# A change to a kernel

A Trainium2 kernel in Tile. Each change is traced through the code before it is run; then its result is given, and at the end why.

## The inputs

From the reference program:

~~~python
kernel_name = 'mk_gnn_resnorm_d4_gnn_r16_1344f4'
~~~

The reference program's inputs, by name, type and shape:

~~~text
x: float32 [3125, 128]
src: int32 [53125]
dst: int32 [53125]
edge_attr_32: float32 [53125, 32]
edge_attr_32_n2: float32 [53125, 32]
edge_type_16: int32 [53125]
edge_type_8: int32 [53125]
L0_gnn_W1: float32 [4, 128, 128]
L0_gnn_b1: float32 [4, 128]
L0_gnn_W2: float32 [4, 128, 128]
L0_gnn_b2: float32 [4, 128]
L1_gnn_W: float32 [8, 128, 128]
L1_gnn_root: float32 [128, 128]
L1_gnn_bias: float32 [128]
L2_gnn_weight: float32 [8, 128, 128]
L2_gnn_comp: float32 [16, 8]
L2_gnn_attn_w1: float32 [320, 128]
L2_gnn_attn_b1: float32 [128]
L2_gnn_attn_w2: float32 [128, 1]
L2_gnn_attn_b2: float32 [1]
L2_gnn_update: float32 [128, 128]
L3_gnn_W: float32 [8, 128, 128]
L3_gnn_bias_term: float32 [8, 128]
L3_gnn_gate_weight: float32 [8, 128, 1]
L3_gnn_gate_bias: float32 [8, 1]
L3_gnn_loop_weight: float32 [128, 128]
~~~

## The kernel

This version passes the check below. Parts that the changes do not touch are left out, as marked.

~~~python
import math
from contextlib import ExitStack
import concourse.bass as bass
import concourse.tile as tile
from concourse import mybir
from concourse._compat import with_exitstack
from concourse.masks import make_identity
F32 = mybir.dt.float32
BF16 = mybir.dt.bfloat16
I32 = mybir.dt.int32
AF = mybir.ActivationFunctionType
OP = mybir.AluOpType
AX = mybir.AxisListType
PE = mybir.EngineType.PE
P = 128
N = 3125
D = 128
E = 53125
NB = (N + P - 1) // P
NP = NB * P
TAIL = N - (NB - 1) * P
BANK = 512
BPB = BANK // P
NCH = (NB + BPB - 1) // BPB
EP = 125
EC = E // EP
NT = (E + NB * (P - 1)) // P
NT = (NT + 7) // 8 * 8
REC = 4
GRP = 8
RB = 2 * BANK
EPS = 1e-5
W = 16
WA = 12
TE = (E + P - 1) // P
FULL = TE - 1
LASTN = E - FULL * P
QR = TE // 4
F16 = mybir.dt.float16
# ... lines 40 to 45 stand in the diff
LINE = N - 9 - 8 * E // P
LATE = [16, 20, 24, 28, 32, 36]
PADDST = 4095
@with_exitstack
def any_order(ctx: ExitStack, tc: tile.TileContext, a: dict, out: bass.AP):
    nc = tc.nc
    R8 = a["L1_gnn_W"].shape[0]
    R16, NBASE = a["L2_gnn_comp"].shape
    NL = a["L0_gnn_W1"].shape[0]
    DE = a["edge_attr_32"].shape[1]
    const = ctx.enter_context(tc.tile_pool(name="const", bufs=1))
    dram = ctx.enter_context(tc.tile_pool(name="dram", bufs=1, space=bass.MemoryType.DRAM))
    psum = ctx.enter_context(tc.tile_pool(name="psum", bufs=1, space=bass.MemoryType.PSUM))
# ... lines 59 to 62 left out
    xtab = [dram.tile([NP, D], F32, name=f"xtab{l}") for l in range(NL)]
# ... lines 64 to 66 left out
    ident = const.tile([P, P], F32, name="ident")
    make_identity(nc, ident)
    iota_row = const.tile([P, P], F32, name="iota_row")
    nc.gpsimd.iota(iota_row, pattern=[[1, P]], base=0, channel_multiplier=0,
                   allow_small_or_imprecise_dtypes=True)
    iota_p = const.tile([P, 1], F32, name="iota_p")
    nc.gpsimd.iota(iota_p, pattern=[[0, 1]], base=0, channel_multiplier=1,
                   allow_small_or_imprecise_dtypes=True)
# ... lines 75 to 78 left out
    eps = const.tile([P, 1], F32, name="eps")
# ... lines 80 to 83 left out
    srcI = const.tile([P, NT], I32, name="srcI")
# ... lines 85 to 95 left out
    def row(ap, n):
        return bass.AP(tensor=ap.tensor, offset=ap.offset, ap=[[0, P], [1, n]])
    with tc.tile_pool(name="bins", bufs=1) as bp:
        raw = {}
        for n_, eng in (("dst", nc.sync), ("src", nc.scalar), ("edge_type_8", nc.sync), ("edge_type_16", nc.scalar)):
# ... lines 101 to 112 left out
        nc.vector.tensor_scalar(blkI, raw["dst"], 7, None, op0=OP.arith_shift_right)
        blk = bp.tile([EP, EC], F32, name="blk")
        nc.vector.tensor_copy(blk, blkI)
        dstf = bp.tile([EP, EC], F32, name="dstf")
        nc.vector.tensor_copy(dstf, raw["dst"])
        nc.vector.tensor_copy(meta[:, :, 0], raw["src"])
# ... lines 119 to 127 left out
        cnt = bp.tile([EP, NB], F32, name="cnt")
        nc.vector.tensor_copy(cnt, rank[:, :, EC - 1])
        before = bp.tile([P, P], F32, name="before")
        nc.vector.tensor_scalar(before, iota_row, iota_p, None, op0=OP.is_gt)
# ... lines 132 to 141 left out
        base = bp.tile([P, NB], F32, name="base")
# ... lines 143 to 155 left out
        nc.vector.scalar_tensor_tensor(rowI, posI, float(NT), tileI, op0=OP.mult, op1=OP.add)
# ... lines 157 to 163 left out
        nc.gpsimd.iota(iota_t, pattern=[[1, NT]], base=0, channel_multiplier=0,
                       allow_small_or_imprecise_dtypes=True)
# ... lines 166 to 171 left out
        W1 = load("W1", [P, NL, D], a["L0_gnn_W1"].rearrange("l i o -> i l o"))
        W2 = load("W2", [P, NL, D], a["L0_gnn_W2"].rearrange("l i o -> i l o"))
# ... lines 174 to 176 left out
        b2 = load("b2", [P, NL * D], row(a["L0_gnn_b2"], NL * D))
        rW = load("rW", [P, R8, D], a["L1_gnn_W"].rearrange("r i o -> i r o"))
        root = load("root", [P, D], a["L1_gnn_root"])
        rbias = load("rbias", [1, D], a["L1_gnn_bias"].rearrange("(a o) -> a o", a=1))
        aw1s = load("aw1s", [P, D], a["L2_gnn_attn_w1"][0:D, :])
        aw1d = load("aw1d", [P, D], a["L2_gnn_attn_w1"][D:2 * D, :])
        aw1e = load("aw1e", [2 * DE, D], a["L2_gnn_attn_w1"][2 * D:2 * D + 2 * DE, :])
        ab1 = load("ab1", [1, D], a["L2_gnn_attn_b1"].rearrange("(a o) -> a o", a=1))
        aw2 = load("aw2", [P, D], row(a["L2_gnn_attn_w2"], D))
        ab2 = load("ab2", [P, 1], row(a["L2_gnn_attn_b2"], 1))
        upd = load("upd", [P, D], a["L2_gnn_update"])
        gW = load("gW", [P, R8, D], a["L3_gnn_W"].rearrange("r i o -> i r o"))
# ... lines 189 to 191 left out
        gloop = load("gloop", [P, D], a["L3_gnn_loop_weight"])
        esrc = load("esrc", [R16, 1], a["src"][0:R16].rearrange("(p o) -> p o", o=1))
        edst = load("edst", [R16, 1], a["dst"][0:R16].rearrange("(p o) -> p o", o=1))
        ea = const.tile([R16, 2 * DE], F32, name="ea")
# ... lines 196 to 205 left out
    gat = ctx.enter_context(tc.tile_pool(name="gat", bufs=8))
    ohp = ctx.enter_context(tc.tile_pool(name="ohp", bufs=6))
    big = ctx.enter_context(tc.tile_pool(name="big", bufs=1))
    wk = ctx.enter_context(tc.tile_pool(name="wk", bufs=2))
    bases = ctx.enter_context(tc.tile_pool(name="bases", bufs=1))
    def blocks(j):
        b0 = j * BPB
# ... lines 213 to 218 left out
        _, v = nc.values_load_multi_w_load_instructions(
            boff[0:1, which, t0:t0 + GRP], engines=[PE], min_val=0, max_val=most,
            skip_runtime_bounds_check_because="a count of at most NB - 1 blocks, times a constant")
        return v
    def gather(dst, table, idx):
        nc.gpsimd.indirect_dma_start(out=dst, out_offset=None, in_=table,
                                     in_offset=bass.IndirectOffsetOnAxis(ap=idx, axis=0))
    def aggregate(table, idx, weight=None, feature_major=False, beside=None):
# ... lines 227 to 230 left out
                xg = gat.tile([P, D], F32, name="xg")
# ... lines 232 to 245 left out
        off = offsets(t0, 1, (NB - 1) * R8)
# ... lines 247 to 250 left out
        off = offsets(t0, 1, (NB - 1) * R8)
# ... lines 252 to 265 left out
    def layer_norm(r, dst, nb):
        s = wk.tile([P, BPB], F32, name="ln_s")
        nc.vector.tensor_reduce(s[:, :nb], r, AX.X, OP.add)
        nc.vector.tensor_scalar(s[:, :nb], s[:, :nb], 1.0 / D, None, op0=OP.mult)
        nc.vector.tensor_tensor(r, r, s[:, :nb].unsqueeze(2).to_broadcast([P, nb, D]), OP.subtract)
        sq = wk.tile([P, BPB, D], F32, name="ln_sq")
        nc.scalar.activation(sq[:, :nb, :], r, AF.Square)
        v = wk.tile([P, BPB], F32, name="ln_v")
        nc.vector.tensor_reduce(v[:, :nb], sq[:, :nb, :], AX.X, OP.add)
        nc.scalar.activation(v[:, :nb], v[:, :nb], AF.Sqrt, bias=eps, scale=1.0 / D)
        nc.vector.reciprocal(v[:, :nb], v[:, :nb])
        nc.vector.tensor_tensor(dst, r, v[:, :nb].unsqueeze(2).to_broadcast([P, nb, D]), OP.mult)
    def transpose_x(j):
        b0, nb = blocks(j)
# ... lines 280 to 283 left out
        b0, nb = blocks(j)
# ... lines 285 to 290 left out
        rows = table.rearrange("(n r) o -> n (r o)", r=w.shape[1])
# ... lines 292 to 298 left out
                to = wk.tile([P, RB], F32, name="to", bufs=2)
# ... lines 300 to 358 left out
        b0, nb = blocks(j)
# ... lines 360 to 366 left out
    ends = []
    for n_, idx in (("xs", esrc), ("xd", edst)):
# ... lines 369 to 387 left out
        b0, nb = blocks(j)
# ... lines 389 to 397 left out
        b0, nb = blocks(j)
# ... lines 399 to 406 left out
    def gated(to, ps):
        nc.vector.tensor_tensor(to, ps, gbias, OP.add)
        pr = wk.tile([P, RB], F32, name="pr", bufs=1)
# ... lines 410 to 421 left out
    for j in range(NCH):
        b0, nb = blocks(j)
        r = residual(j)
        y = wk.tile([P, BPB, D], F32, name="y", bufs=2)
        layer_norm(r[:, :nb], y[:, :nb], nb)
        full = min(nb, NB - 1 - b0)
        if full:
            nc.sync.dma_start(out[b0 * P:(b0 + full) * P, :].rearrange("(b p) d -> p b d", p=P), y[:, :full])
# ... lines 430 to 449 stand in the diff
    identh = keep_.tile([P, P], BF16, name="identh")
    regs = keep_.tile([33, TE], I32, name="regs")
    offs, sto = regs[0:1, :], regs[32:33, :]
    lo, hi = pre["lo"], pre["hi"]
    found = keep_.tile([QR, 1], F32, name="found")
    tmp_ctx = ExitStack()
    tmp = tmp_ctx.enter_context(tc.tile_pool(name="g_tmp", bufs=1, side="right"))
    raw, f = {}, {}
    for n, (name, pad) in enumerate((("dst", PADDST), ("src", 0), ("edge_type_8", 0), ("edge_type_16", 0))):
        eng = (nc.sync, nc.scalar)[n % 2]
# ... lines 460 to 469 left out
    nc.gpsimd.iota(iotah, pattern=[[1, NK]], base=0, channel_multiplier=0, allow_small_or_imprecise_dtypes=True)
    nc.gpsimd.iota(iota, pattern=[[1, 2 * P]], base=0, channel_multiplier=0, allow_small_or_imprecise_dtypes=True)
    at = tmp.tile([1, TE], F32, name="at")
    nc.gpsimd.iota(at, pattern=[[1, TE]], base=0, channel_multiplier=0, allow_small_or_imprecise_dtypes=True)
    line = tmp.tile([1, TE], F32, name="line")
    nc.gpsimd.iota(line, pattern=[[8, TE]], base=LINE, channel_multiplier=0, allow_small_or_imprecise_dtypes=True)
    nc.vector.memset(ones, 1.0)
    def turn(dst, r, copy):
        pt = psum.tile([P, BANK], F32, name="pa", bufs=3)
# ... lines 479 to 482 left out
        f[name] = into if into is not None else tmp.tile([QR, 4, P], F32, name="f_" + name)
# ... lines 484 to 486 left out
    lohi = psum.tile([P, 2, BANK], F32, name="pr", bufs=1)
# ... lines 488 to 490 left out
            nc.tensor.matmul(lohi[0:1, i, k * QR:k * QR + m], f["dst"][:, k, c:c + 1], ident[:QR, :m], start=True, stop=True)
    nc.tensor.matmul(lohi[0:1, 1, TE - 1:TE], f["dst"][:, 3, LASTN - 1:LASTN], ident[:QR, QR - 1:QR], start=True, stop=True)
    fl("src")
    rel = tmp.tile([QR, 4, P], F32, name="rel")
    nc.vector.tensor_tensor(rel, f["dst"], f["dst"][:, :, 0:1].to_broadcast([QR, 4, P]), OP.subtract)
    sbI = tmp.tile([QR, 4, P], I32, name="sbI")
    nc.vector.tensor_scalar(sbI, raw["src"], 7, None, op0=OP.arith_shift_right)
# ... lines 498 to 500 left out
    nc.vector.scalar_tensor_tensor(kb, sb, float(WK), rel, op0=OP.mult, op1=OP.add)
    mod = tmp.tile([QR, 4, P], F32, name="mod")
    nc.vector.scalar_tensor_tensor(mod, sb, -float(P), f["src"], op0=OP.mult, op1=OP.add)
# ... lines 504 to 517 left out
    row = tmp.tile([1, TE], F32, name="row")
# ... lines 519 to 523 left out
    nc.vector.tensor_tensor(same[:, 1:], lo[:, 1:], hi[:, :FULL], OP.is_equal)
    nc.vector.tensor_tensor(row, row, same, OP.mult)
    nc.vector.tensor_scalar(row, row, float(WA), 0.0, op0=OP.add, op1=OP.max)
    nc.vector.tensor_scalar(sto, row, float(WA), None, op0=OP.min)
    def later(i, r):
        t = tmp.tile([P, TE], F32, name="turned", bufs=2)
        turn(t, r, nc.scalar.copy)
        nc.sync.dma_start(keys[:, i, :], t)
# ... lines 532 to 537 stand in the diff
            later(0, rel)
        elif i == 2:
            t8 = fl("edge_type_8", sb)
            later(3, t8)
        elif i == 3:
            nc.vector.scalar_tensor_tensor(mod, rel, float(R8), f["edge_type_8"], op0=OP.mult, op1=OP.add)
            later(1, mod)
        elif i == 4:
# ... lines 546 to 552 left out
    def checks(own):
        first, last = dst0[:, 0, :], dst0[:, 1, :]
# ... lines 555 to 577 left out
        rows = own.tile([1, 1], F32, name="rows")
# ... lines 579 to 584 left out
    xs = []
    def room():
        late_ctx["xs"] = ctx.enter_context(tc.tile_pool(name="g_xs", bufs=1, side="right"))
        late_ctx["wk"] = ctx.enter_context(tc.tile_pool(name="g_wk", bufs=1, side="right"))
        xs.extend(late_ctx["xs"].tile([P, BPB if j < NCH - 1 else NB - BPB * (NCH - 1), 3, D], BF16, name=f"xs{j}")
                  for j in range(NCH))
        nc.vector.memset(xs[NCH - 1], 0.0)
        return late_ctx["wk"]
    def cols(j):
        return j * BANK, min(N, (j + 1) * BANK)
    def values(rowap, engine, bounds):
        _, v = nc.values_load_multi_w_load_instructions(
# ... lines 597 to 609 stand in the diff
    def first_parts(j):
        b0, nb = blocks(j)
        xn = wk.tile([P, BPB, D], F32, name="xn")
# ... lines 613 to 619 stand in the diff
            m = min(P, N - b * P)
# ... lines 621 to 634 stand in the diff
        b0, nb = blocks(j)
        acc = psum.tile([P, BANK], F32, name="acc", bufs=2)
        for s in range(NB):
            for i in range(3):
                nc.tensor.matmul(acc[:, :n], xs[s // BPB][:, s % BPB, i, :], AT[:, s, c0:c1],
                                 start=s == 0 and i == 0, stop=s == NB - 1 and i == 2)
                if (3 * s + i) % 2:
                    yield
        hT = wk.tile([P, BANK], F32, name="hT")
        nc.vector.tensor_copy(hT[:, :n], acc[:, :n])
        yield
        pr = psum.tile([P, 2, BANK], F32, name="pr", bufs=1)
        nc.tensor.matmul(pr[:, 0, :n], W1[l], hT[:, :n], start=True, stop=True)
        yield
        yT = wk.tile([P, BANK], F32, name="yT")
        nc.scalar.activation(yT[:, :n], pr[:, 0, :n], AF.Relu, bias=b1[:, l:l + 1])
        yield
        rows = P if nb > 1 else n
# ... lines 653 to 659 stand in the diff
    sp_ctx = ExitStack()
    def keep(l, j, pr, rows, nb):
        b0 = j * BPB
# ... lines 663 to 669 stand in the diff
        for j in range(NCH):
            b0, nb = blocks(j)
            rows = P if b0 + nb < NB else TAIL
            (nc.sync, nc.scalar)[j % 2].dma_start(xs[j][:rows, :nb], xsd[l][b0 * P:b0 * P + (nb - 1) * P + rows].rearrange(
                "(b p) i d -> p b i d", p=rows))
    with tc.tile_pool(name="g_hot", bufs=4) as hots:
        old = None
        under = []
        for t in range(TE):
            if t % GRP == 0:
                n = min(GRP, TE - t)
                og = values(offs[:, t:t + n], mybir.EngineType.Activation, [low(u) for u in range(t, t + n)])
                sg = values(sto[:, t:t + n], PE, [(0, WA)] * n)
            if t in LATE:
                late(LATE.index(t))
            if t == LATE[-1]:
# ... lines 686 to 697 stand in the diff
            nc.vector.tensor_scalar(ohk, iotah, keyb[:, t:t + 1], None, op0=OP.is_equal)
            ps = psum.tile([P, BANK], F32, name="pa", bufs=3)[:, :NK]
            nc.tensor.matmul(ps, ohs, ohk, start=True, stop=t == 0)
            ps3 = ps.rearrange("p (s w) -> p s w", w=WK)
            if t > 0:
                nc.tensor.matmul(ps3[:, :, 0:1], old[0], old[1].rearrange("p (s w) -> p s w", w=WK)[:, :, bass.ds(sg[t % GRP], 1)],
# ... lines 704 to 709 stand in the diff
            for j in range(NCH):
                if t == last_tile(cols(j)[1]):
                    add_self(j)
                    under.append(dense(0, j, keep))
    with tc.tile_pool(name="g_checks", bufs=1) as own:
        checks(own)
    keep_ctx.close()
    ep = outer.enter_context(tc.tile_pool(name="f_edges", bufs=1))
    edges = ep.tile([P, 4, TE], F32, name="edges")
    nc.scalar.dma_start(edges, keys[:, :, :])
# ... lines 720 to 731 stand in the diff
        rows = P if b0 + nb < NB else TAIL
        xi = last.tile([P, BPB, D], F32, name="xi", bufs=2)
        nc.scalar.dma_start(xi[:rows, :nb, :], a["x"][b0 * P:b0 * P + (nb - 1) * P + rows, :].rearrange(
            "(b p) d -> p b d", p=rows))
        nc.vector.tensor_tensor(xi[:rows, :nb, :], xi[:rows, :nb, :],
                                b2[l][:rows].unsqueeze(1).to_broadcast([rows, nb, D]), OP.add)
        return xi
    last = ctx.enter_context(tc.tile_pool(name="g_last", bufs=1))
    xi = [input_rows(0)]
    def norm(l, j, pr, rows, nb):
        b0 = j * BPB
        if j + 1 < NCH:
# ... lines 744 to 757 stand in the diff
    for k in range(nb):
        nc.vector.bn_stats(st[:, k, :], r[:, k, :])
        nc.vector.bn_aggr(mv[:, k, :], st[:, k, :])
    rs = wk.tile([P, BPB], F32, name="ln_rs", bufs=2)[:rows, :nb]
    nc.scalar.activation(rs, mv[:, :, 1], AF.Sqrt, bias=eps[:rows])
    nc.vector.reciprocal(rs, rs)
    for k in range(nb):
        nc.vector.tensor_scalar(dst[:, k, :], r[:, k, :], mv[:, k, 0:1], rs[:, k:k + 1], op0=OP.subtract, op1=OP.mult)
# ... lines 766 to 773 left out
def in_order(ctx: ExitStack, tc: tile.TileContext, a: dict, out: bass.AP, pre: dict):
    nc = tc.nc
    R8 = a["L1_gnn_W"].shape[0]
    R16, NBASE = a["L2_gnn_comp"].shape
    NL = a["L0_gnn_W1"].shape[0]
    DE = a["edge_attr_32"].shape[1]
    GX = D + R8
    ident, iota, ones, lo = (pre[k] for k in ("ident", "iota", "ones", "lo"))
    dram = ctx.enter_context(tc.tile_pool(name="f_dram", bufs=1, space=bass.MemoryType.DRAM))
    xtab = [dram.tile([NP, D], F32, name=f"fx{l}") for l in range(2)]
    gtab = dram.tile([NP, GX], F32, name="gtab")
# ... lines 785 to 826 stand in the diff
        W2["aw1s"] = load("aw1s", [P, D], a["L2_gnn_attn_w1"][0:D, :])
        W2["aw1d"] = load("aw1d", [P, D], a["L2_gnn_attn_w1"][D:2 * D, :])
        W2["aw1e"] = load("aw1e", [2 * DE, D], a["L2_gnn_attn_w1"][2 * D:2 * D + 2 * DE, :])
        W2["ab1"] = load("ab1", [1, D], a["L2_gnn_attn_b1"].rearrange("(a o) -> a o", a=1))
        W2["aw2"] = load("aw2", [P, D], row(a["L2_gnn_attn_w2"], D))
        W2["ab2"] = load("ab2", [P, 1], row(a["L2_gnn_attn_b2"], 1))
        W2["upd"] = load("upd", [P, D], a["L2_gnn_update"])
        W2["bases"] = load("bases", [P, NBASE, D], a["L2_gnn_weight"].rearrange("b i o -> i b o"))
        W2["gW"] = gW = load("gW", [P, R8, D], a["L3_gnn_W"].rearrange("r i o -> i r o"))
        W2["gb8"] = load("gb8", [R8, D], a["L3_gnn_bias_term"])
        W2["ggb"] = load("ggb", [P, R8], row(a["L3_gnn_gate_bias"], R8))
# ... lines 838 to 847 stand in the diff
        nc.scalar.copy(eaT, pt[:2 * DE, :R16])
# ... lines 849 to 858 stand in the diff
            nc.vector.tensor_reduce(V[:, r:r + 1], gg, AX.X, OP.add)
        nc.vector.tensor_add(gconst, gconst, W2["ggb"])
        rep = W2["rep"] = const.tile([R16, GRP, R16], F32, name="f_rep")
        nc.vector.tensor_copy(rep, ident[:R16, :R16].unsqueeze(1).to_broadcast([R16, GRP, R16]))
        mine = const.tile([GRP, GRP, R16], F32, name="f_mine")
        nc.vector.tensor_copy(mine, ident[:GRP, :GRP].unsqueeze(2).to_broadcast([GRP, GRP, R16]))
        pt = psum.tile([P, P], F32, name="pm", bufs=2)
        nc.tensor.matmul(pt[:, :GRP], mine.rearrange("k q r -> k (q r)"), ident[:GRP, :GRP], start=True, stop=True)
        mask = W2["mask"] = const.tile([P, GRP], F32, name="f_mask")
        nc.scalar.copy(mask, pt[:, :GRP])
        dcol = W2["dcol"] = const.tile([P, W, NBASE], F32, name="f_dcol")
        nc.vector.tensor_copy(dcol, iota[:, :W].unsqueeze(2).to_broadcast([P, W, NBASE]))
    def values(rowap, engine, bounds):
        _, v = nc.values_load_multi_w_load_instructions(
# ... lines 873 to 892 stand in the diff
        nc.tensor.transpose(pt[:, :m], x, ident[:m, :m])
# ... lines 894 to 900 stand in the diff
        b = 0
        def coefficients(t):
            m = min(GRP, TE - t)
            oh = hots(et16, R16, "h16", t)
            pt = psum.tile([P, BANK], F32, name="pr", bufs=1)
            nc.tensor.transpose(pt[:m * R16, :P], oh[:, :m].rearrange("p q r -> p (q r)"), ident)
            ohT = wk.tile([P, P], F32, name="ohT")
            nc.scalar.copy(ohT[:m * R16], pt[:m * R16, :P])
            pc = psum.tile([P, BANK], F32, name="pr", bufs=1)
# ... lines 910 to 914 left out
        for t in range(TE):
# ... lines 916 to 919 left out
            if t % GRP == 0:
                m = min(GRP, TE - t)
                if counted:
                    r8 = hots(et8, R8, "h8" + "ab"[layer == 3], t, cdt)
                    hq = hots(dlq, WQ, "hq" + "ab"[layer == 3], t, cdt)
                else:
                    if t == 0:
                        coefficients(0)
# ... lines 928 to 936 stand in the diff
                nc.vector.tensor_tensor(rg[:, :n], r8[:, t0 % GRP:t0 % GRP + n, :], xg[:, :n, D:GX], OP.mult)
                g = wk.tile([P, 4], F32, name="g")
                nc.vector.tensor_reduce(g[:, :n], rg[:, :n], AX.X, OP.add)
                ready = [(u, xg, rg[:, u % 4, :], g[:, u % 4:u % 4 + 1]) for u in range(t0, t + 1)]
            elif layer == 3:
                ready = []
            else:
                ready = [(t, xg, r8[:, q, :] if counted else None, None)]
            for u, x, r, gate in ready:
# ... lines 946 to 959 left out
                last = u % 4 == 3 or u == TE - 1
# ... lines 961 to 967 left out
                while b < NB and last_tile(min(N, (b + 1) * P)) <= u and (last or not counted):
                    c1 = min(N, (b + 1) * P)
# ... lines 970 to 976 left out
        pb = psum.tile([P, D], F32, name="pm", bufs=2)[:s.shape[2]]
# ... lines 978 to 986 left out
    def finish1(b, blk, s):
        m = s.shape[2]
        xb = rows_of(xtab[0], b)
        pt = psum.tile([P, P], F32, name="pm", bufs=2)
# ... lines 991 to 995 left out
        pb = psum.tile([P, D], F32, name="pm", bufs=2)[:m]
        nc.tensor.matmul(pb, xt, root, start=True, stop=True)
        acc = wk.tile([P, D], F32, name="acc")[:m]
        nc.vector.tensor_tensor(acc, pb, rbias[:m], OP.add)
        for h in range(0, R8, BPB):
            pr = psum.tile([P, BANK], F32, name="pr", bufs=1)[:m]
            for r in range(BPB):
                nc.tensor.matmul(pr[:, r * D:(r + 1) * D], s[:, h + r, :], rW[:, h + r, :], start=True, stop=True)
            for r in range(BPB):
# ... lines 1005 to 1013 stand in the diff
        if t == 120:
            later_weights()
# ... lines 1016 to 1027 stand in the diff
    nc.tensor.matmul(pb[:R16, :D], gT[:, 1, :], W2["aw1d"], start=False, stop=False)
    nc.tensor.matmul(pb[:R16, :D], W2["eaT"], W2["aw1e"], start=False, stop=False)
    nc.tensor.matmul(pb[:R16, :D], ones[0:1, :R16], W2["ab1"], start=False, stop=True)
    eh = const.tile([R16, D], F32, name="f_eh")
    nc.vector.scalar_tensor_tensor(eh, pb[:R16, :D], 0.0, W2["aw2"][:R16, :], op0=OP.max, op1=OP.mult)
# ... lines 1033 to 1037 left out
    pt = psum.tile([P, P], F32, name="pm", bufs=2)
# ... lines 1039 to 1042 left out
    nc.vector.tensor_tensor(bd, W2["mask"].unsqueeze(2).to_broadcast([P, GRP, NBASE]),
                            acr.unsqueeze(1).to_broadcast([P, GRP, NBASE]), OP.mult)
    def finish2(b, blk, s):
        m = s.shape[2]
        xb = rows_of(xtab[1], b)
        xt = turned(xb)
        pd = psum.tile([P, P], F32, name="pm", bufs=2)[:, :m]
        nc.tensor.matmul(pd, ones[:R8, :], cnt[:, blk], start=True, stop=True)
        nc.scalar.copy(cnt[:, blk], zero[:R8].to_broadcast([R8, m]))
# ... lines 1052 to 1058 stand in the diff
        nc.tensor.matmul(pg[:, :R8], xt, W2["V"], start=True, stop=True)
# ... lines 1060 to 1067 stand in the diff
        xt = turned(xb)
        def first(pb):
            nc.tensor.matmul(pb, xt, W2["gloop"], start=True, stop=False)
            nc.tensor.matmul(pb, cnt[:, blk], W2["gb8"], start=False, stop=False)
# ... lines 1072 to 1078 stand in the diff
    pp = ctx.enter_context(tc.tile_pool(name="pre", bufs=1))
    pre = {
        "ident": pp.tile([P, P], F32, name="p_ident"),
        "iota": pp.tile([P, 2 * P], F32, name="p_iota"),
        "ones": pp.tile([P, P], F32, name="p_ones"),
        "lo": pp.tile([1, TE], F32, name="lo"),
        "hi": pp.tile([1, TE], F32, name="hi"),
        "flag": pp.tile([1, 1], I32, name="flag"),
# ... lines 1087 to 1111 left out
~~~

## The check

Each version is built for the chip and then run in the instruction-level simulator with its race detector on. The run must end, and the outputs must be finite and agree with the reference within bounds. A version can fail by a data race, a semaphore race, a deadlock, NaN or inf, wrong values, a read of memory that it has not written, or a refusal by the build. The simulator fills memory that was never written with NaN and refuses most reads of bytes that still belong to an earlier tile. Tile gives a tile its slot at its first write; tiles of one tag take their slots in the order in which the code first writes them, while other ready work may be reordered; a deadlock over slots is found when the kernel is built.

## Change 1, to the kernel above

~~~diff
--- before.py
+++ after.py
@@ -40,6 +40,11 @@
 WK = WA + 1
 NK = NB * WK
 WQ = 40
+B1, B2 = NB - 5, NB - 2
+Z1, Z2 = B1 * P, B2 * P + 1
+EARLY = {1: 16, 2: 16, 3: 20}
+NEAR = max(EARLY.values())
+FROM = {1: B1, 2: B2, 3: B2}
 NR = 8
 DGRP = 16
 DRIFT = 40.0
@@ -430,20 +435,18 @@
         if full < nb:
             nc.sync.dma_start(out[(NB - 1) * P:, :], y[:TAIL, full])
 @with_exitstack
-def gin_layers(ctx: ExitStack, tc: tile.TileContext, a: dict, pre: dict, outer: ExitStack, eps, srcI, xtab):
+def gin_layers(ctx: ExitStack, tc: tile.TileContext, a: dict, pre: dict, outer: ExitStack, eps, idx, xtab, tail, zero_rows, AT, parts, srcrow, prepare, start):
     nc = tc.nc
     NL = a["L0_gnn_W1"].shape[0]
     R8 = a["L1_gnn_W"].shape[0]
     ident, iota, ones, flag = (pre[k] for k in ("ident", "iota", "ones", "flag"))
     dram = ctx.enter_context(tc.tile_pool(name="g_dram", bufs=1, space=bass.MemoryType.DRAM))
     psum = ctx.enter_context(tc.tile_pool(name="g_psum", bufs=1, space=bass.MemoryType.PSUM))
-    big = ctx.enter_context(tc.tile_pool(name="g_big", bufs=1, side="right"))
     keep_ctx = ExitStack()
     keep_ = keep_ctx.enter_context(tc.tile_pool(name="g_keep", bufs=1))
     xsd = [dram.tile([NP, 3, D], BF16, name=f"xsd{l}") for l in range(NL - 1)]
     keys = dram.tile([P, 4, TE], F32, name="keys")
     srcs = dram.tile([P, TE], I32, name="srcs")
-    AT = big.tile([P, NB, N + WA], BF16, name="AT")
     places = keep_.tile([P, 2, TE], F32, name="places")
     srcmod, keyb = places[:, 0, :], places[:, 1, :]
     iotah = keep_.tile([P, NK], F16, name="iotah")
@@ -532,6 +535,10 @@
     turnedI = tmp.tile([P, TE], I32, name="turnedI")
     def late(i):
         if i == 0:
+            rowh = tmp.tile([NEAR // 4, 4 * P], F16, name="rowh")
+            nc.vector.tensor_scalar(rowh, f["src"][:NEAR // 4].rearrange("q k p -> q (k p)"), -float(B1 * P), None, op0=OP.add)
+            nc.sync.dma_start(srcrow.rearrange("(q e) -> q e", q=NEAR // 4), rowh)
+            further(nc, f["src"], f["src"])
             turn(turnedI, f["src"], nc.vector.tensor_copy)
             nc.sync.dma_start(srcs[:, :], turnedI)
         elif i == 1:
@@ -597,13 +604,16 @@
             rowap, engines=[engine], min_val=0, max_val=max(b for _, b in bounds),
             skip_runtime_bounds_check_because="the drift of every tile was checked before this path was taken")
         return [x.with_bounds(min_val=b[0], max_val=b[1]) for x, b in zip(v, bounds)]
-    def split(xn, to, nb, rows=P):
-        for i in range(3):
-            if i < 2:
-                nc.scalar.copy(to[:rows, :nb, i, :], xn[:rows, :nb, :])
-                nc.vector.tensor_tensor(xn[:rows, :nb, :], xn[:rows, :nb, :], to[:rows, :nb, i, :], OP.subtract)
-            else:
-                nc.vector.tensor_copy(to[:rows, :nb, i, :], xn[:rows, :nb, :])
+    def split(xn, to, nb, rows=P, rest=None):
+        x = xn[:rows, :nb, :]
+        for i in range(2):
+            y = x if rest is None else rest[:rows, :nb, :]
+            tc.keep_in_program_order(nc.scalar.copy(to[:rows, :nb, i, :], x))
+            yield
+            tc.keep_in_program_order(nc.vector.tensor_tensor(y, x, to[:rows, :nb, i, :], OP.subtract))
+            x = y
+            yield
+        tc.keep_in_program_order(nc.vector.tensor_copy(to[:rows, :nb, 2, :], x))
     def blocks(j):
         b0 = j * BPB
         return b0, min(BPB, NB - b0)
@@ -613,7 +623,9 @@
         rows = P if b0 + nb < NB else TAIL
         nc.sync.dma_start(xn[:rows, :nb, :], a["x"][b0 * P:b0 * P + (nb - 1) * P + rows, :].rearrange(
             "(b p) d -> p b d", p=rows))
-        split(xn, xs[j], nb, rows)
+        for _ in range(6):
+            yield
+        yield from split(xn, xs[j], nb, rows)
     def add_self(j):
         b0, nb = blocks(j)
         for b in range(b0, b0 + nb):
@@ -621,14 +633,14 @@
             o = AT[:, b, b * P:b * P + m]
             nc.vector.tensor_tensor(o, o, identh[:, :m], OP.add)
     W1, W2, b2 = {}, {}, {}
-    def weights(l):
+    def weights(l, eng):
         W1[l] = wk.tile([P, D], F32, name="W1", bufs=2)
-        nc.scalar.dma_start(W1[l], a["L0_gnn_W1"][l])
+        eng.dma_start(W1[l], a["L0_gnn_W1"][l])
         W2[l] = wk.tile([P, D], F32, name="W2", bufs=2)
-        nc.scalar.dma_start(W2[l], a["L0_gnn_W2"][l])
+        eng.dma_start(W2[l], a["L0_gnn_W2"][l])
         b2[l] = wk.tile([P, D], F32, name="b2", bufs=2)
         ap = a["L0_gnn_b2"][l]
-        nc.scalar.dma_start(b2[l], bass.AP(tensor=ap.tensor, offset=ap.offset, ap=[[0, P], [1, D]]))
+        eng.dma_start(b2[l], bass.AP(tensor=ap.tensor, offset=ap.offset, ap=[[0, P], [1, D]]))
     def dense(l, j, finish):
         c0, c1 = cols(j)
         n = c1 - c0
@@ -653,7 +665,7 @@
         for q in range(nb):
             nc.tensor.matmul(pr[:rows, 1, q * P:(q + 1) * P], yT[:, q * P:q * P + rows], W2[l], start=True, stop=True)
         yield
-        finish(l, j, pr[:rows, 1, :nb * D].rearrange("p (q d) -> p q d", d=D), rows, nb)
+        yield from finish(l, j, pr[:rows, 1, :nb * D].rearrange("p (q d) -> p q d", d=D), rows, nb)
     def run(stages):
         for _ in stages:
             pass
@@ -663,7 +675,8 @@
         xn = wk.tile([P, BPB, D], F32, name="xn")
         nc.vector.tensor_tensor(xn[:rows, :nb, :], pr, b2[l][:rows].unsqueeze(1).to_broadcast([rows, nb, D]), OP.add)
         sp = sp_pool.tile([P, BPB, 3, D], BF16, name="sp")
-        split(xn, sp, nb, rows)
+        yield
+        yield from split(xn, sp, nb, rows)
         nc.sync.dma_start(xsd[l][b0 * P:b0 * P + (nb - 1) * P + rows].rearrange("(b p) i d -> p b i d", p=rows),
                           sp[:rows, :nb])
     def back(l):
@@ -686,12 +699,13 @@
                 wk = room()
                 b1 = wk.tile([P, NL], F32, name="b1")
                 with nc.allow_non_contiguous_dma(reason="a few columns"):
-                    nc.scalar.dma_start(b1, a["L0_gnn_b1"].rearrange("l o -> o l"))
-                weights(0)
-                nc.scalar.dma_start(srcI, srcs[:, :])
+                    nc.sync.dma_start(b1, a["L0_gnn_b1"].rearrange("l o -> o l"))
+                weights(0, nc.sync)
+                zero_rows()
+                tc.keep_in_program_order(nc.scalar.dma_start(idx["all"], srcs[:, :]))
                 sp_pool = sp_ctx.enter_context(tc.tile_pool(name="g_parts", bufs=1, side="right"))
-            if t % 8 == 5 and (t - LATE[-1]) // 8 in range(NCH):
-                first_parts((t - LATE[-1]) // 8)
+            if t > LATE[-1] and (t - LATE[-1]) % 9 == 1 and (t - LATE[-1]) // 9 < NCH:
+                under.append(first_parts((t - LATE[-1]) // 9))
             ohs = hots.tile([P, P], BF16, name="ohs")
             nc.vector.tensor_scalar(ohs, iotah[:, :P], srcmod[:, t:t + 1], None, op0=OP.is_equal)
             ohk = hots.tile([P, NK], BF16, name="ohk", bufs=3)
@@ -704,6 +718,9 @@
                                  start=False, stop=True)
             old = (ohs, ohk)
             nc.scalar.copy(AT[:, :, bass.ds(og[t % GRP], WA)], ps3[:, :, :WA])
+            if t == TE - 1:
+                for layer, z in ((1, Z1), (2, Z2)):
+                    tc.keep_in_program_order(nc.vector.tensor_scalar(idx[layer], idx["all"][:, :NEAR], z, None, op0=OP.min))
             for stages in list(under):
                 if next(stages, "done") == "done":
                     under.remove(stages)
@@ -720,12 +737,12 @@
     for stages in under:
         run(stages)
     for l in range(1, NL - 1):
-        weights(l)
+        weights(l, nc.scalar)
         back(l - 1)
         for j in range(NCH):
             run(dense(l, j, keep))
     l = NL - 1
-    weights(l)
+    weights(l, nc.scalar)
     back(l - 1)
     def input_rows(j):
         b0, nb = blocks(j)
@@ -744,14 +761,44 @@
             xi.append(input_rows(j + 1))
         xn = wk.tile([P, BPB, D], F32, name="xn")
         nc.vector.tensor_tensor(xn[:rows, :nb, :], pr, xi[j][:rows, :nb, :], OP.add)
-        y = last.tile([P, BPB, D], F32, name="y")
-        layer_norm(nc, wk, eps, xn[:rows, :nb, :], y[:rows, :nb, :], rows, nb)
-        nc.sync.dma_start(xtab[b0 * P:b0 * P + (nb - 1) * P + rows, :].rearrange("(b p) d -> p b d", p=rows),
-                          y[:rows, :nb, :])
+        if nb > 1:
+            y = last.tile([P, BPB, D], F32, name="y")
+            layer_norm(nc, wk, eps, xn[:, :nb, :], y[:, :nb, :], P, nb)
+            if b0 < B1:
+                nc.sync.dma_start(xtab[b0 * P:(b0 + nb) * P, :].rearrange("(b p) d -> p b d", p=P), y[:, :nb, :])
+            else:
+                for u, v in ((B1, B2), (B2, NB - 1)):
+                    nc.sync.dma_start(xtab[at_row(u):at_row(u) + (v - u) * P, :].rearrange("(b p) d -> p b d", p=P),
+                                      y[:, u - b0:v - b0, :])
+                rest = last.tile([P, BPB, D], F32, name="rest")
+                beside_last.append(split(y, parts[:, :nb, :, :D], nb, rest=rest))
+        else:
+            layer_norm(nc, wk, eps, xn[:rows, :1, :], tail[:, 0:1, :D], rows, 1)
+            nc.sync.dma_start(xtab[at_row(NB - 1):at_row(NB - 1) + TAIL, :], tail[:, 0, :D])
+            small_parts(nc, parts[:rows, B2 - B1 + 1, :, :D], tail[:, 0, :D], xn[:rows, 0, :])
+        if b0 + nb == B1 - BPB:
+            prepare()
+        if b0 + nb == B1:
+            start()
+        yield
+    beside_last = []
     for j in range(NCH):
-        run(dense(l, j, norm))
+        for k, _ in enumerate(dense(l, j, norm)):
+            if beside_last and k > 3 * NB // 2:
+                next(beside_last[0], None)
+    run(beside_last[0])
     sp_ctx.close()
     return edges
+def at_row(b):
+    return b * P + (b >= B1) + (b >= B2)
+def further(nc, dst, x):
+    nc.vector.scalar_tensor_tensor(dst, x, float(B2 * P), x, op0=OP.is_ge, op1=OP.add)
+    nc.vector.scalar_tensor_tensor(dst, dst, float(B1 * P), dst, op0=OP.is_ge, op1=OP.add)
+def small_parts(nc, to, y, rest):
+    nc.vector.tensor_copy(to[:, 0, :], y)
+    nc.vector.tensor_tensor(rest, y, to[:, 0, :], OP.subtract)
+    nc.vector.tensor_copy(to[:, 1, :], rest)
+    nc.vector.tensor_tensor(to[:, 2, :], rest, to[:, 1, :], OP.subtract)
 def layer_norm(nc, wk, eps, r, dst, rows, nb):
     st = wk.tile([P, BPB, 6], F32, name="ln_st", bufs=2)[:rows, :nb]
     mv = wk.tile([P, BPB, 2], F32, name="ln_mv", bufs=2)[:rows, :nb]
@@ -785,42 +832,103 @@
     own = ctx.enter_context(tc.tile_pool(name="f_own", bufs=1))
     eps = own.tile([P, 1], F32, name="f_eps")
     nc.vector.memset(eps, EPS)
-    srcI = own.tile([P, TE], I32, name="f_srcI")
-    edges = gin_layers(tc, a, pre, ctx, eps, srcI, xtab[0])
+    idx = {n: own.tile([P, w], I32, name=f"f_idx_{n}") for n, w in (("all", TE), (1, NEAR), (2, NEAR))}
+    srcrow = dram.tile([NEAR * P], F16, name="srcrow")
+    width = 2 * (N + WA)
+    words = (NB * width + 63) // 64 * 16
+    arena = ctx.enter_context(tc.tile_pool(name="f_arena", bufs=1, side="right")).tile([P, words], F32, name="arena")
+    AT = arena.bitcast(BF16)[:, :NB * (N + WA)].rearrange("p (s c) -> p s c", s=NB)
+    def view(off, shape, dt):
+        size = math.prod(shape[1:]) * (2 if dt in (BF16, F16) else 4)
+        v = arena[:shape[0], off // 4:(off + size) // 4]
+        if dt != F32:
+            v = v.bitcast(dt)
+        names = "abc"[:len(shape) - 1]
+        return v.rearrange(f"p ({' '.join(names)}) -> p {' '.join(names)}", **{n: k for n, k in zip(names, shape[1:])})
+    def in_row(s, off=0):
+        return (s * width + 63) // 64 * 64 + off
+    QUAD = 4 * GX * 4
+    ring = [view(in_row(s, k * QUAD), [P, 4, GX], F32) for s in range(3) for k in range(2)]
+    sources = view(in_row(3), [P, 16 * P], F16), view(in_row(5), [P, (NEAR - 16) * P], F16)
+    parts = view(in_row(4), [P, NB - B1, 3, GX], BF16)
+    first_hots = [view(in_row(16 + i), [P, EARLY[1] * P], BF16) for i in range(NB - B1)]
+    SUMS = (4 * words - (N + W) * NR * 4) // 64 * 64
+    spots = {"cnt": in_row(5, 2 * (NEAR - 16) * P)}
+    spots["rW"] = spots["cnt"] + 4 * NP
+    spots["gW"] = spots["rW"] + 4 * R8 * D
+    spots["ring"] = spots["gW"] + 4 * R8 * D
+    ring += [view(o, [P, 4, GX], F32) for o in (spots["ring"], in_row(3, 2 * 16 * P), in_row(4, 2 * 3 * GX * (NB - B1)) // 64 * 64 + 64)]
+    assert spots["ring"] + QUAD <= SUMS
+    for i, name in enumerate(("root", "rbias", "aw1s", "aw1d", "aw2", "upd", "gloop")):
+        spots[name] = in_row(i // 3, 2 * QUAD + i % 3 * 4 * D)
+    pcol = own.tile([P, NB - B1], F32, name="f_pcol")
+    nc.gpsimd.iota(pcol, pattern=[[P, NB - B1]], base=0, channel_multiplier=1, allow_small_or_imprecise_dtypes=True)
+    quad_count = [0]
+    tail = own.tile([TAIL, 2, GX], F32, name="f_tail")
+    nc.vector.memset(tail[0:1, 0, :], 0.0)
+    def zero_rows():
+        for table, n in ((xtab[0], D), (xtab[1], D), (gtab, GX)):
+            for z in (Z1, Z2):
+                tc.keep_in_program_order(nc.sync.dma_start(table[z:z + 1, :], tail[0:1, 0, :n]))
+    def gather(dst, table, idx):
+        nc.gpsimd.indirect_dma_start(out=dst, out_offset=None, in_=table,
+                                     in_offset=bass.IndirectOffsetOnAxis(ap=idx, axis=0))
+    def next_quad():
+        quad_count[0] += 1
+        return ring[(quad_count[0] - 1) % len(ring)]
+    def first_rows(layer, table, width):
+        quads = []
+        for t in range(EARLY[layer]):
+            if t % 4 == 0:
+                quads.append(next_quad())
+            gather(quads[-1][:, t % 4, :width], table[:(Z1 if layer == 1 else Z2) + 1, :], idx[min(layer, 2)][:, t:t + 1])
+        return quads
+    def prepare():
+        for t, to in ((0, sources[0]), (16, sources[1])):
+            n = to.shape[1]
+            row_ = srcrow[t * P:t * P + n]
+            nc.sync.dma_start(to, bass.AP(tensor=row_.tensor, offset=row_.offset, ap=[[0, P], [1, n]]))
+        for i in range(NB - B1):
+            tc.keep_in_program_order(nc.vector.tensor_scalar(first_hots[i], sources[0], pcol[:, i:i + 1], None, op0=OP.is_equal))
+    quads1 = []
+    edges = gin_layers(tc, a, pre, ctx, eps, idx, xtab[0], tail, zero_rows, AT, parts, srcrow, prepare,
+                       lambda: quads1.extend(first_rows(1, xtab[0], D)))
     dlr, key8, et16, et8 = (edges[:, i, :] for i in range(4))
-    big = ctx.enter_context(tc.tile_pool(name="f_sums", bufs=1, side="right"))
-    gat = ctx.enter_context(tc.tile_pool(name="f_gat", bufs=6, side="right"))
     ohp = ctx.enter_context(tc.tile_pool(name="f_ohp", bufs=6, side="right"))
     const = ctx.enter_context(tc.tile_pool(name="f_const", bufs=1, side="right"))
     wk = ctx.enter_context(tc.tile_pool(name="f_wk", bufs=2, side="right"))
     psum = ctx.enter_context(tc.tile_pool(name="f_psum", bufs=1, space=bass.MemoryType.PSUM))
-    sums = big.tile([P, NP * NR], F32, name="sums")
+    sums = view(SUMS, [P, (N + W) * NR], F32)
     sums3 = sums.rearrange("p (d r) -> p d r", r=NR)
     zero = const.tile([P, 1], F32, name="f_zero")
     nc.vector.memset(zero, 0.0)
-    def clear(b, engine=nc.scalar.copy):
-        engine(sums[:, b * P * NR:(b + 1) * P * NR], zero.to_broadcast([P, P * NR]))
-    clear(0, nc.vector.tensor_copy)
+    def clear(b):
+        c1 = (b + 1) * P if b < NB - 1 else N + W
+        tc.keep_in_program_order(nc.scalar.copy(sums[:, b * P * NR:c1 * NR], zero.to_broadcast([P, (c1 - b * P) * NR])))
+    clear(0)
+    step = pre["hi"]
+    lo4 = lo.rearrange("o (q k) -> o q k", k=4)
+    nc.vector.tensor_tensor(step.rearrange("o (q k) -> o q k", k=4), lo4, lo4[:, :, 0:1].to_broadcast([1, QR, 4]), OP.subtract)
     offs = const.tile([1, TE], I32, name="f_offs")
     nc.vector.tensor_copy(offs, lo)
-    step = const.tile([1, TE], F32, name="f_step")
-    lo4 = lo.rearrange("o (q k) -> o q k", k=4)
-    nc.vector.tensor_tensor(step.rearrange("o (q k) -> o q k", k=4), lo4, lo4[:, :, 0:1].to_broadcast([1, QR, 4]), OP.subtract)
     pt = psum.tile([P, BANK], F32, name="pr", bufs=1)
     nc.tensor.matmul(pt[:, :TE], ones[0:1, :], step, start=True, stop=True)
     dlq = const.tile([P, TE], F32, name="f_dlq")
     nc.vector.tensor_tensor(dlq, dlr, pt[:, :TE], OP.add)
     def load(name, shape, src):
-        t = const.tile(shape, src.dtype, name="f_" + name)
-        nc.sync.dma_start(t, src)
+        t = view(spots[name], shape, F32) if name in spots else const.tile(shape, src.dtype, name="f_" + name)
+        tc.keep_in_program_order(nc.sync.dma_start(t, src))
         return t
     def row(ap, n):
         return bass.AP(tensor=ap.tensor, offset=ap.offset, ap=[[0, P], [1, n]])
     rW = load("rW", [P, R8, D], a["L1_gnn_W"].rearrange("r i o -> i r o"))
     root = load("root", [P, D], a["L1_gnn_root"])
     rbias = load("rbias", [P, D], row(a["L1_gnn_bias"], D))
-    cnt = const.tile([R8, NP], F32, name="f_cnt")
-    nc.vector.memset(cnt, 0.0)
+    cnt = view(spots["cnt"], [R8, NP], F32)
+    for k in range(1):
+        more = const.tile([P, 4, GX], F32, name=f"f_ring{k}")
+        ring.append(more)
+    tc.keep_in_program_order(nc.scalar.copy(cnt, zero[:R8].to_broadcast([R8, NP])))
     W2 = {}
     def later_weights():
         W2["comp"] = load("comp", [R16, NBASE], a["L2_gnn_comp"])
@@ -838,10 +946,24 @@
         W2["gloop"] = load("gloop", [P, D], a["L3_gnn_loop_weight"])
         W2["ends"] = const.tile([2 * R16, 1], I32, name="f_ends")
         for i, name in enumerate(("src", "dst")):
-            nc.sync.dma_start(W2["ends"][i * R16:(i + 1) * R16, :], a[name][0:R16].rearrange("(p o) -> p o", o=1))
+            tc.keep_in_program_order(nc.sync.dma_start(W2["ends"][i * R16:(i + 1) * R16, :], a[name][0:R16].rearrange("(p o) -> p o", o=1)))
+        some = const.tile([2 * R16, 2], F32, name="f_ends_f")
+        nc.vector.tensor_copy(some[:, 0:1], W2["ends"])
+        further(nc, some[:, 1:2], some[:, 0:1])
+        nc.vector.tensor_scalar(some[:, 1:2], some[:, 1:2], float(Z2), None, op0=OP.min)
+        nc.vector.tensor_copy(W2["ends"], some[:, 1:2])
+        nodesI = const.tile([P, 2 * R16], I32, name="f_nodesI")
+        for i, name in enumerate(("src", "dst")):
+            tc.keep_in_program_order(nc.sync.dma_start(nodesI[:, i * R16:(i + 1) * R16], row(a[name], R16)))
+        nodes = const.tile([P, 2 * R16], F32, name="f_nodes")
+        nc.vector.tensor_copy(nodes, nodesI)
+        nc.vector.tensor_scalar(nodes, nodes, -float(B1 * P), None, op0=OP.add)
+        W2["end_hots"] = const.tile([P, NB - B2, 2 * R16], BF16, name="f_end_hots")
+        for i in range(NB - B2):
+            nc.vector.tensor_scalar(W2["end_hots"][:, i, :], nodes, pcol[:, B2 - B1 + i:B2 - B1 + i + 1], None, op0=OP.is_equal)
         ea = const.tile([R16, 2 * DE], F32, name="f_ea")
-        nc.sync.dma_start(ea[:, :DE], a["edge_attr_32"][0:R16, :])
-        nc.sync.dma_start(ea[:, DE:], a["edge_attr_32_n2"][0:R16, :])
+        tc.keep_in_program_order(nc.sync.dma_start(ea[:, :DE], a["edge_attr_32"][0:R16, :]))
+        tc.keep_in_program_order(nc.sync.dma_start(ea[:, DE:], a["edge_attr_32_n2"][0:R16, :]))
         eaT = W2["eaT"] = const.tile([2 * DE, R16], F32, name="f_eaT")
         pt = psum.tile([P, P], F32, name="pm", bufs=2)
         nc.tensor.transpose(pt[:2 * DE, :R16], ea, ident[:R16, :R16])
@@ -849,10 +971,10 @@
         V = W2["V"] = const.tile([P, R8], F32, name="f_V")
         gconst = W2["gconst"] = const.tile([P, R8], F32, name="f_gconst")
         for r in range(R8):
-            gg = wk.tile([P, D], F32, name="gg")
-            nc.sync.dma_start(gg, row(a["L3_gnn_gate_weight"][r], D))
-            gb = wk.tile([P, D], F32, name="gb")
-            nc.sync.dma_start(gb, row(a["L3_gnn_bias_term"][r], D))
+            gg = wk.tile([P, D], F32, name="xb", bufs=4)
+            tc.keep_in_program_order(nc.sync.dma_start(gg, row(a["L3_gnn_gate_weight"][r], D)))
+            gb = wk.tile([P, D], F32, name="xb", bufs=4)
+            tc.keep_in_program_order(nc.sync.dma_start(gb, row(a["L3_gnn_bias_term"][r], D)))
             nc.vector.tensor_tensor(gb, gb, gg, OP.mult)
             nc.vector.tensor_reduce(gconst[:, r:r + 1], gb, AX.X, OP.add)
             nc.vector.tensor_tensor(gg, gW[:, r, :], gg, OP.mult)
@@ -873,20 +995,29 @@
             rowap, engines=[engine], min_val=0, max_val=max(b for _, b in bounds),
             skip_runtime_bounds_check_because="the drift of every tile was checked before this path was taken")
         return [x.with_bounds(min_val=b[0], max_val=b[1]) for x, b in zip(v, bounds)]
-    def gather(dst, table, idx):
-        nc.gpsimd.indirect_dma_start(out=dst, out_offset=None, in_=table,
-                                     in_offset=bass.IndirectOffsetOnAxis(ap=idx, axis=0))
     def hots(keys_, n, name, t, dt=F32):
         m = min(GRP, TE - t)
         oh = wk.tile([P, GRP, n], dt, name=name)
         nc.vector.tensor_tensor(oh[:, :m], iota[:, :n].unsqueeze(1).to_broadcast([P, m, n]),
                                 keys_[:, t:t + m].unsqueeze(2).to_broadcast([P, m, n]), OP.is_equal)
         return oh
+    tables = [xtab[0], xtab[1], gtab]
     def rows_of(table, b):
-        m = min(P, N - b * P)
+        if b == NB - 1:
+            return tail[:, tables.index(table) % 2, :D]
         t = wk.tile([P, D], F32, name="xb", bufs=4)
-        nc.sync.dma_start(t[:m], table[b * P:b * P + m, :D])
-        return t[:m]
+        nc.sync.dma_start(t, table[at_row(b):at_row(b) + P, :D])
+        return t
+    def keep_rows(table, b, y):
+        m = y.shape[0]
+        nc.sync.dma_start(table[at_row(b):at_row(b) + m, :], y)
+        if b >= B2:
+            rest = wk.tile([P, GX], F32, name="rest", bufs=1)
+            small_parts(nc, parts[:m, b - B1, :, :y.shape[1]], y, rest[:m, :y.shape[1]])
+    def new_rows(layer, name, m, width):
+        if m == P:
+            return wk.tile([P, 1, width], F32, name=name)
+        return tail[:, layer % 2:layer % 2 + 1, :width]
     def turned(x):
         m = x.shape[0]
         pt = psum.tile([P, P], F32, name="pm", bufs=2)
@@ -894,7 +1025,7 @@
         t = wk.tile([P, P], F32, name="xT", bufs=3)
         nc.scalar.copy(t[:, :m], pt[:, :m])
         return t[:, :m]
-    def relational(layer, table, width, finish, beside=lambda t: None):
+    def relational(layer, quads, table, width, finish, beside=lambda t: None):
         counted = layer in (1, 3)
         cgroups = {}
         cdt = BF16 if layer == 1 else F32
@@ -928,9 +1059,29 @@
                     if t + GRP < TE:
                         coefficients(t + GRP)
             q = t % GRP
-            if t % 4 == 0:
-                xg = gat.tile([P, 4, GX], F32, name="xg")
-            gather(xg[:, t % 4, :width], table, srcI[:, t:t + 1])
+            if t < EARLY[layer]:
+                xg = quads[t // 4]
+                near = range(FROM[layer], NB)
+                if layer == 1:
+                    missing = [h[:, t * P:(t + 1) * P] for h in first_hots]
+                elif t % 4 == 0:
+                    four = wk.tile([P, NB - B2, 4 * P], BF16, name="late_hots")
+                    for i in range(NB - B2):
+                        nc.vector.tensor_scalar(four[:, i, :], sources[t // 16][:, t % 16 * P:(t % 16 + 4) * P],
+                                                pcol[:, B2 - B1 + i:B2 - B1 + i + 1], None, op0=OP.is_equal)
+                if layer > 1:
+                    missing = [four[:, i, t % 4 * P:(t % 4 + 1) * P] for i in range(NB - B2)]
+                px = psum.tile([P, GX], F32, name="pm", bufs=2)
+                for b_, h in zip(near, missing):
+                    m = P if b_ < NB - 1 else TAIL
+                    for i in range(3):
+                        nc.tensor.matmul(px[:, :width], h[:m], parts[:m, b_ - B1, i, :width],
+                                         start=b_ == near[0] and i == 0, stop=b_ == NB - 1 and i == 2)
+                nc.vector.tensor_tensor(xg[:, t % 4, :width], xg[:, t % 4, :width], px[:, :width], OP.add)
+            else:
+                if t % 4 == 0:
+                    xg = next_quad()
+                gather(xg[:, t % 4, :width], table[:N + 2, :], idx["all"][:, t:t + 1])
             if layer == 3 and t % 4 == min(4, TE - t // 4 * 4) - 1:
                 t0, n = t - t % 4, t % 4 + 1
                 rg = wk.tile([P, 4, R8], F32, name="rg")
@@ -1005,9 +1156,9 @@
                 v = wk.tile([P, D], F32, name="acc")[:m]
                 nc.vector.scalar_tensor_tensor(v, pr[:, r * D:(r + 1) * D], ci[:, h + r:h + r + 1], acc, op0=OP.mult, op1=OP.add)
                 acc = v
-        y = wk.tile([P, 1, D], F32, name="y")[:m]
+        y = new_rows(1, "y", m, D)
         normed(acc, xb, y)
-        nc.sync.dma_start(xtab[1][blk, :], y[:, 0, :])
+        keep_rows(xtab[1], b, y[:, 0, :])
     def beside1(t):
         if t == 0:
             clear(1)
@@ -1016,12 +1167,18 @@
         for b in range(2, NB):
             if t == max(1, first_tile(b * P) - GRP):
                 clear(b)
-    relational(1, xtab[0][:N, :], D, finish1, beside1)
+    relational(1, quads1, xtab[0], D, finish1, beside1)
     g = const.tile([2 * R16, D], F32, name="f_xe")
-    gather(g, xtab[1][:N, :], W2["ends"])
+    gather(g, xtab[1][:Z2 + 1, :], W2["ends"])
+    quads2 = first_rows(2, xtab[1], D)
     gT = const.tile([P, 2, R16], F32, name="f_xeT")
     pt = psum.tile([P, P], F32, name="pm", bufs=2)
-    nc.tensor.transpose(pt[:, :2 * R16], g, ident[:2 * R16, :2 * R16])
+    nc.tensor.matmul(pt[:, :2 * R16], g, ident[:2 * R16, :2 * R16], start=True, stop=False)
+    for b in range(B2, NB):
+        m = P if b < NB - 1 else TAIL
+        for i in range(3):
+            nc.tensor.matmul(pt[:, :2 * R16], parts[:m, b - B1, i, :D], W2["end_hots"][:m, b - B2, :],
+                             start=False, stop=b == NB - 1 and i == 2)
     nc.vector.tensor_copy(gT.rearrange("p e r -> p (e r)"), pt[:, :2 * R16])
     pb = psum.tile([P, D], F32, name="pm", bufs=2)
     nc.tensor.matmul(pb[:R16, :D], gT[:, 0, :], W2["aw1s"], start=True, stop=False)
@@ -1052,7 +1209,7 @@
         xd = wk.tile([P, P], F32, name="xd")[:, :m]
         nc.vector.tensor_tensor(xd, xt, pd, OP.mult)
         pb = by_relation(s, W2["bases"], lambda pb: nc.tensor.matmul(pb, xd, W2["upd"], start=True, stop=False))
-        yg = wk.tile([P, 1, GX], F32, name="yg")[:m]
+        yg = new_rows(2, "yg", m, GX)
         normed(pb, xb, yg[:, :, :D])
         xt = turned(yg[:, 0, :D])
         pg = psum.tile([P, P], F32, name="pm", bufs=2)[:m]
@@ -1060,8 +1217,8 @@
         gs = wk.tile([P, R8], F32, name="gs")[:m]
         nc.vector.tensor_tensor(gs, pg[:, :R8], W2["gconst"][:m], OP.add)
         nc.scalar.activation(yg[:, 0, D:], gs, AF.Sigmoid)
-        nc.sync.dma_start(gtab[blk, :], yg[:, 0, :])
-    relational(2, xtab[1][:N, :], D, finish2)
+        keep_rows(gtab, b, yg[:, 0, :])
+    relational(2, quads2, xtab[1], D, finish2)
     def finish3(b, blk, s):
         m = s.shape[2]
         xb = rows_of(gtab, b)
@@ -1072,7 +1229,7 @@
         y = wk.tile([P, 1, D], F32, name="y")[:m]
         normed(by_relation(s, W2["gW"], first), xb, y)
         nc.sync.dma_start(out[blk, :], y[:, 0, :])
-    relational(3, gtab[:N, :], GX, finish3)
+    relational(3, first_rows(3, gtab, GX), gtab, GX, finish3)
 @with_exitstack
 def gnn_kernel(ctx: ExitStack, tc: tile.TileContext, a: dict, out: bass.AP):
     nc = tc.nc
~~~

### Trace

1. The diff, hunk by hunk.
- Constants `B1, B2, Z1, Z2, EARLY, NEAR, FROM`.
- `gin_layers` loses its pool `g_big` and takes `AT`, `parts`, `srcrow`, `prepare` and `start` from outside.
- `late(0)` adds `rowh`, a DMA to `srcrow`, and `further` on `f["src"]`.
- `split`, `first_parts` and `keep` become generators; `weights` takes an engine.
- The tile loop adds `zero_rows()`, `idx["all"]`, and `idx[1]` and `idx[2]` at the last tile.
- `norm` writes `xtab` at `at_row`, fills `parts` and `tail`, and calls `prepare()` and `start()`.
- `in_order` puts `AT`, `ring`, `sources`, `parts`, `first_hots`, `sums`, `cnt` and weights into one `arena`.
- `later_weights`, `rows_of`, `keep_rows`, `new_rows`, `relational`, and `finish1` to `finish3` follow the new row numbers and add missing rows by matmul.

2. Constants. N = 3125, so NB = 25, TAIL = 53, NP = 3200, NCH = 7. TE = 416 and QR = 104. B1 = 20, B2 = 23, Z1 = 2560, Z2 = 23·128+1 = 2945, NEAR = 20. GX = 136. In the arena, `width = 2 * (N + WA)` = 6274 bytes and `words` = 2451·16 = 39216, or 156864 bytes. AT takes 25·6274 = 156850 bytes, so it fits. Row s of AT starts at byte 6274·s, and column c lies at 6274·s + 2c.

3. Row numbers. `at_row(19)` = 2432, `at_row(20)` = 2561, `at_row(23)` = 2946 and `at_row(24)` = 3074. Rows 2560 and 2945 stay free, which are Z1 and Z2. `further` adds 1 from node 2560 and then, through the second compare, 1 to each shifted or unshifted index of 2560 or more. The first compare tests 2944: node 2944 becomes 2945 and then 2946; node 2560 becomes 2561. The last node, 3124, becomes 3126, inside `table[:N + 2, :]`. The numbering closes.

4. Are the zero rows written before they are gathered? `nc.vector.memset(tail[0:1, 0, :], 0.0)` stands before `gin_layers`, and `zero_rows()` at t = 36 copies it to both rows of all three tables. The tail is overwritten only in `norm` for j = 6. For layer 1, `tensor_scalar(idx[layer], ..., z, None, op0=OP.min)` holds indices at 2560, and `table[:Z1 + 1]` ends just there. Rows 0 to 2559 come from j = 0 to 4, all before `start()`. This gather meets written rows only.

5. Who writes `srcrow`? `rowh` is [5, 512], from `f["src"][:5]`, where row q holds tiles 4q to 4q+3; `q=NEAR // 4` splits 2560 elements into 5·512. It is made before `further`, so it holds src − 2560, from −2560 to 564. In F16 the values that matter, 0 to 564, are exact. `prepare` reads elements 0 to 2047 and 2048 to 2559. Those are written.

6. The generators. `first_parts` starts at t = 37, 46, ..., 91, and each is stepped once per tile from `under`. It takes six waits plus four split steps, about eleven steps, so j = 0's split overlaps j = 1's load; `xn` is one slot of `g_wk` unless a count in the unprinted lines differs. Its writers and readers are emitted in an order where j = 1's DMA can be traced before j = 0's split is finished. j = 0 begins at t = 37 and yields six times: steps at t = 37 to 42 consume the waits, t = 43 the first copy, 44 the subtract, 45 the copy, 46 the subtract, 47 the last copy. j = 1 is appended at t = 46, after j = 0 in the list. Its DMA would follow j = 0's second subtract at t = 46, while j = 0's last `tensor_copy` of `x` comes at t = 47. Is the first slot still needed? With `rest` None, x is the xn tile and its last read is at t = 47, after j = 1's first write. Counting once more: `split` yields after each of the four operations, and a resumption runs to the next yield. Resumption 1 (t = 37) does the DMA and the first wait, 2 to 6 the other waits (to t = 42), 7 (t = 43) copies, 8 subtracts, 9 copies, 10 (t = 46) subtracts and yields, and the tail of `split` runs at 11 (t = 47). The first-write order therefore places the next xn inside the old tile's life if `g_wk` has one slot. The printed line is `tc.tile_pool(name="g_wk", bufs=1, side="right")`, and `xn` has no `bufs`. The DMA waits for a release that follows the copy on another engine's queue; sync is not Vector, so that copy can still issue and no cycle is formed. The stall closes.

7. Arena views against AT's remaining reads. In the last layer, `dense(l, j, norm)` reads `AT[:, s, c0:c1]` for every s, and `prepare` runs under `if b0 + nb == B1 - BPB`, that is 16: j = 3, b0 = 12. By then columns 0 to 2047 are consumed; j = 4 still has to read 2048 to 2559. Does each view that `prepare` writes end below column 2048 of its row?
- `sources[0]`: `in_row(3)` = 18822 rounded up to 18880, with 16·128·2 = 4096 bytes, ending at 22976. Column 2048 of row 3 lies at 18822 + 4096 = 22918. The view runs 58 bytes past, over columns 2048 to 2076.
- `first_hots[0]`: 16·6274 = 100384, rounded to 100416, ending at 104512; column 2048 is at 104480. It runs 16 columns past.
- `first_hots[1]`: 106658 to 106688, 30 bytes past, 15 columns.
- `sources[1]`: 31424 to 32448, well below column 2048 of row 5.
The rounding to 64 uses up a margin that is exactly zero.

8. Does order save it? `prepare()` is traced inside dense(3)'s finish, before `dense(l, 4, norm)` is begun. Tile tracks true dependencies on the arena, so dense(4)'s matmuls with s = 3 and s = 16, 17 and so on wait for these writes and read the new bytes. It is no race; it is a deterministic overwrite.

9. What do the bytes mean? Columns 2048 to 2076 of row 3 now hold F16 src − 2560 of edges 2019 to 2047, the same in all partitions, read as BF16. F16 −2560 is 0xE900, which as BF16 has exponent 210, a magnitude of 2^83. Magnitudes from about 480 up read as 2^64 or more, which covers most sources in 0 to 3124. `acc` for those destinations reaches about 1e20 to 1e26, still finite in fp32. It passes W1, Relu and W2 into `xn`. `bn_stats` then forms a variance near 1e40 to 1e52, beyond fp32, so inf; `AF.Sqrt` keeps inf, and the scaled row is 0 or NaN depending on how the statistics combine.

10. The other places. `parts` spans 25152 to 29232 and is written after j = 5; j = 6 reads row 4 from 25096 + 6144 = 31240, so it is clear. The first six ring quads end 4352 bytes into a row, column 2176, and are written after j = 4: clear.

11. Weighing. The overwrite of AT before dense(4) is certain on every schedule, and nothing before it is shown to fail. The forecast is an overflow to inf in the normalisation of nodes 2048 to 2076; if the statistics yield only zero rows and no check sees the inf, wrong values would appear instead.

Verdict before the run: it produces NaN or inf (chance of passing: 6 in 100).

### Result

The version produced NaN or inf.

~~~text
NonfiniteError: ln_st_8069 has 52 nonfinite elements, 6.770833333333333%
~~~

## Trying a fix

Step 7 found it, and steps 8 and 9 carry it on: `prepare()` overwrites columns 2048 to 2076 before `dense(l, 4, norm)`. The message's 768 elements are one `bn_stats` output of 128·6; its 52 fit two overflowed variances in 26 of those 29 rows.

~~~diff
--- before.py
+++ after.py
@@ -777,7 +777,6 @@
             nc.sync.dma_start(xtab[at_row(NB - 1):at_row(NB - 1) + TAIL, :], tail[:, 0, :D])
             small_parts(nc, parts[:rows, B2 - B1 + 1, :, :D], tail[:, 0, :D], xn[:rows, 0, :])
-        if b0 + nb == B1 - BPB:
+        if b0 + nb == B1:
             prepare()
-        if b0 + nb == B1:
             start()
         yield
~~~

After j = 4 only columns from 2560 on, byte 5120 of a row, are still read. The furthest view of `prepare` ends less than 64 bytes past byte 4096, so AT stays intact. No space is added, and the hot rows still stand before layer 1 reads them. The risk is a later fault that the overflow hid: a view of the arena, the order of tiles in `srcrow`, or a row number in layers 1 to 3. Chance of passing: 77 in 100.

The patched version passed the check.

The run confirms that `prepare()` after j = 4 leaves AT intact for the check, and that none of the feared later faults appears; the patched version was not run on a chip. It cures the fault for `sources[0]` and all five `first_hots` views at once. It gives up the overlap of `prepare()` with `dense(l, 4, norm)`. The run does not test the split of the 52 elements over 26 rows.

## Why change 1 failed

The deciding rule comes from the code: a view may take AT's bytes only once no later block reads them. Before the change, AT was a tile of its own in the pool `g_big`, and no other view lay over its bytes. A chip would be harmed: traced order puts the overwrite before the reads.

The trace in hindsight. The forecast was right, by the right cause: step 7 found the overrun and step 9 the overflow. Step 3 misstates `further` in "adds 1 from node 2560 and then": the first compare adds 1 only from node 2944 and the second adds 1 from 2560, which is what the step's own figures use. Step 4 is false in "overwritten only in `norm` for j = 6": `new_rows(2, "yg", m, GX)` writes `tail[:, 0:1]` again, well after `zero_rows()`. Step 10 is false in "column 2176": rounding adds 62 bytes in row 1, so its second quad ends at column 2207, still below 2560. Step 6 rests on a guess about slot release; that code also stands in the patched version. The result settles step 11's doubt: the checker stopped at the statistics.

To carry over. Where views are laid over a buffer still being read in column blocks, add each view's rounded start to its size and compare its end with the first column still to be read when it is written.
